# A change to a kernel

A Trainium2 kernel in raw Bass. Each change is traced through the code before it is run; then its result is given, and at the end why.

## The inputs

The reference program's inputs, by name, type and shape:

~~~text
x: float32 [3125, 64]
src: int32 [100000]
dst: int32 [100000]
edge_attr_64: float32 [100000, 64]
L0_gnn_Wq: float32 [64, 256]
L0_gnn_Wk: float32 [64, 256]
L0_gnn_Wv: float32 [64, 256]
L0_gnn_Wo: float32 [256, 64]
L0_gnn_gamma: float32 [64]
L0_gnn_beta: float32 [64]
L1_gnn_W0: float32 [3, 64, 64]
L1_gnn_b0: float32 [64]
L1_gnn_W1: float32 [3, 64, 64]
L1_gnn_b1: float32 [64]
L2_gnn_W1: float32 [64, 128]
L2_gnn_b1: float32 [128]
L2_gnn_ln_g: float32 [128]
L2_gnn_ln_b: float32 [128]
L2_gnn_W2: float32 [128, 64]
L2_gnn_b2: float32 [64]
L2_gnn_eps: float32 [1]
L3_gnn_fc_w: float32 [64, 64]
L3_gnn_attn_w: float32 [1, 128]
~~~

## The kernel

This version passes the check below. Parts that the changes do not touch are left out, as marked.

~~~python
from contextlib import ExitStack
import numpy as np
import concourse.bass as bass
import concourse.mybir as mybir
F32 = mybir.dt.float32
BF16 = mybir.dt.bfloat16
I32 = mybir.dt.int32
I16 = mybir.dt.int16
ALU = mybir.AluOpType
ACT = mybir.ActivationFunctionType
AX = mybir.AxisListType
P = 128
# ... lines 13 to 16 left out
NB = -(-N // P)
NP = NB * P
LAST = N - (NB - 1) * P
TP = 125
T = 8
GE = TP * T
G = E // GE
W = 40
NPW = NP + W
SP3 = 3
KW = SP3 * W
KEYS = NB * W
MAXWIN = -(-N // W)
IC = 62
assert P * IC > G * MAXWIN and G * GE == E and KEYS <= 1024
# ... lines 32 to 37 left out
class Own:
    def __init__(self, eng, sem, base=0):
        self.eng, self.sem, self.base, self.n = eng, sem, base, 0
    def did(self, ins):
        ins.then_inc(self.sem, 1)
        self.n += 1
        return self.n
    def settle(self, step=None):
        self.eng.wait_ge(self.sem, self.base + (step or self.n))
    def step(self, ins):
        self.did(ins)
        self.settle()
def over(ap, shape):
    return ap.unsqueeze(2).to_broadcast(shape)
def norm_steps(nc, own, src, out, tmp, st, width, relu, act_turn):
# ... lines 53 to 55 left out
    own.step(nc.vector.tensor_scalar(st[:, 1, 0:b], st[:, 0, 0:b], 1.0 / width, None, ALU.mult))
    own.step(nc.vector.tensor_tensor(out, src, over(st[:, 1, 0:b], full), ALU.subtract))
    own.step(nc.vector.tensor_tensor(tmp, out, out, ALU.mult))
    own.step(nc.vector.tensor_reduce(st[:, 0, 0:b], tmp, AX.X, ALU.add))
    own.step(nc.vector.tensor_scalar(st[:, 1, 0:b], st[:, 0, 0:b], 1.0 / width, EPS, ALU.mult, ALU.add))
    own.step(nc.vector.reciprocal(st[:, 2, 0:b], st[:, 1, 0:b]))
    act_turn()
    own.step(nc.vector.tensor_tensor(tmp, out, over(st[:, 3, 0:b], full), ALU.mult))
# ... lines 64 to 67 left out
def prepare(nc, I, S, sb, sem):
# ... lines 69 to 79 left out
    dg = carve(GE, I32)
    ramp = carve(KEYS, I32)
# ... lines 82 to 100 left out
    edges = carve(G * 3 * T).rearrange("p (g k t) -> p g k t", g=G, k=3)
    assert at[0] <= NB * NP
    q = {n: sem("p_" + n) for n in (
        "x", "src", "dst", "dgrp", "w", "const", "own", "ownp", "var", "root", "wdone", "wtp", "wt", "mk", "mkc",
        "tile", "nw", "cum", "items", "h", "htp", "ht", "r", "hi", "rem", "mid", "lo", "stored", "pads", "edges")}
    with nc.Block() as block:
        @block.sync
        def _(sp):
# ... lines 109 to 111 left out
            sp.dma_start(dg[0:G, :], I["dst"].rearrange("(g e) -> g e", g=G)).then_inc(q["dgrp"], 16)
            sp.dma_start(srcI[0:TP, :].rearrange("p (g t) -> p g t", t=T),
                         I["src"].rearrange("(g p t) -> p g t", p=TP, t=T)).then_inc(q["src"], 16)
            sp.dma_start(dstI[0:TP, :].rearrange("p (g t) -> p g t", t=T),
                         I["dst"].rearrange("(g p t) -> p g t", p=TP, t=T)).then_inc(q["dst"], 16)
# ... lines 117 to 119 left out
            sp.wait_ge(q["items"], 1)
            sp.dma_start(S.items.rearrange("(p c) k -> p (c k)", p=P), item.rearrange("p c k -> p (c k)")).then_inc(q["stored"], 16)
# ... lines 122 to 124 left out
            sp.wait_ge(q["lo"], NB)
            sp.dma_start(S.r3[0:NP].rearrange("(b p) s c -> p b (s c)", p=P), R3.rearrange("p b s c -> p b (s c)")).then_inc(q["stored"], 16)
            sp.wait_ge(q["edges"], 1)
            sp.dma_start(S.edges.rearrange("g p k t -> p g (k t)"), edges[0:TP].rearrange("p g k t -> p g (k t)")).then_inc(q["stored"], 16)
            sp.wait_ge(q["stored"], 80)
        @block.gpsimd
        def _(g):
            own = Own(g, q["ownp"])
            own.did(g.memset(S.ident[:, :], 0.0))
            own.did(g.memset(tri, 1.0))
            own.did(g.memset(shift, 0.0))
            g.iota(ramp, pattern=[[1, KEYS]], base=0, channel_multiplier=0).then_inc(q["const"], 1)
            g.iota(ibase, pattern=[[1, IC]], base=0, channel_multiplier=IC).then_inc(q["const"], 1)
            g.iota(w40, pattern=[[W, MAXWIN]], base=W, channel_multiplier=0).then_inc(q["const"], 1)
            g.iota(S.third[:, :], pattern=[[0, 1]], base=0, channel_multiplier=171).then_inc(q["const"], 1)
            own.settle()
            g.affine_select(out=S.ident[:, :], in_=S.ident[:, :], compare_op=ALU.not_equal, fill=1.0, base=0,
                            pattern=[[-1, P]], channel_multiplier=1).then_inc(q["const"], 1)
            g.affine_select(out=tri, in_=tri, compare_op=ALU.is_ge, fill=0.0, base=0,
                            pattern=[[1, P]], channel_multiplier=-1).then_inc(q["const"], 1)
            own.step(g.affine_select(out=shift, in_=shift, compare_op=ALU.not_equal, fill=1.0, base=-1,
                                     pattern=[[-1, P]], channel_multiplier=1))
            own.step(g.affine_select(out=shift, in_=shift, compare_op=ALU.not_equal, fill=-1.0, base=0,
# ... lines 148 to 152 left out
        def _(v):
            own = Own(v, q["own"])
# ... lines 155 to 157 left out
            own.did(v.memset(zero, 0.0))
            own.did(v.memset(S.hpT[:, :], 0.0))
            v.wait_ge(q["const"], 7)
            own.did(v.tensor_copy(S.ramp[:, :], ramp))
            own.did(v.tensor_copy(S.identb[:, :], S.ident[:, :]))
            own.step(v.tensor_scalar(S.third[:, :], S.third[:, :], 9, None, ALU.logical_shift_right))
            own.did(v.tensor_copy(S.thirdf[:, :], S.third[:, :]))
            v.wait_ge(q["dgrp"], 16)
            own.did(v.tensor_reduce(gm[0:G, 0:1], dg[0:G, :], AX.X, ALU.max))
            own.step(v.tensor_reduce(gm[0:G, 1:2], dg[0:G, :], AX.X, ALU.min))
            own.step(v.tensor_tensor(gm[0:G, 2:3], gm[0:G, 0:1], gm[0:G, 1:2], ALU.subtract))
# ... lines 169 to 171 left out
            v.tensor_copy(nwB[0:G, :], gm[0:G, 4:5].to_broadcast([G, P])).then_inc(q["nw"], 1)
            v.wait_ge(q["cum"], 1)
            own.step(v.tensor_tensor(gm[0:G, 5:6], S.bank[1][0:G, 0:1], gm[0:G, 4:5], ALU.subtract))
            own.step(v.scalar_tensor_tensor(gm[0:G, 6:7], gm[0:G, 5:6], -float(W), gm[0:G, 1:2], ALU.mult, ALU.add))
            v.tensor_copy(dB[0:G, :], gm[0:G, 6:7].to_broadcast([G, P])).then_inc(q["nw"], 1)
            own.did(v.tensor_copy(ends[:, 0:G], S.bank[0][:, 0:G]))
            v.wait_ge(q["cum"], 2)
            own.step(v.tensor_copy(jumps[:, 0:G + 1], S.bank[2][:, 0:G + 1]))
            own.did(v.tensor_copy(S.count[:, 0:1], ends[0:1, G - 1:G]))
            own.step(v.scalar_tensor_tensor(jumps[:, G - 1:G], ends[:, G - 1:G], -float(W), jumps[:, G - 1:G], ALU.mult, ALU.add))
            own.step(v.tensor_scalar(jumps[:, G - 1:G], jumps[:, G - 1:G], float(NP - W), None, ALU.add))
# ... lines 183 to 186 left out
            own.step(v.tensor_tensor(past, over(ifl, full), ends[:, 0:G].unsqueeze(1).to_broadcast(full), ALU.is_ge))
            own.step(v.tensor_reduce(gi, past, AX.X, ALU.add))
            own.step(v.tensor_tensor(moved, past, jumps[:, 0:G].unsqueeze(1).to_broadcast(full), ALU.mult))
            own.step(v.tensor_reduce(bi, moved, AX.X, ALU.add))
            own.did(v.tensor_scalar(item[:, :, 0], gi, float(G - 1), None, ALU.min))
            own.step(v.tensor_scalar(bi, bi, jumps[:, G:G + 1], None, ALU.add))
            v.scalar_tensor_tensor(item[:, :, 1], ifl, float(W), bi, ALU.mult, ALU.add).then_inc(q["items"], 1)
# ... lines 194 to 200 left out
            v.wait_ge(q["dst"], 16)
            own.step(v.tensor_scalar(shI, srcI, 7, None, ALU.arith_shift_right))
            own.did(v.tensor_copy(edges[:, :, 1, :], shI.rearrange("p (g t) -> p g t", t=T)))
            own.step(v.tensor_scalar(srcI, srcI, P - 1, None, ALU.bitwise_and))
            own.did(v.tensor_scalar(edges[:, :, 2, :], srcI.rearrange("p (g t) -> p g t", t=T), -1.0, None, ALU.mult))
            own.step(v.tensor_copy(edges[:, :, 0, :], dstI.rearrange("p (g t) -> p g t", t=T)))
            v.sem_inc(q["edges"], 1)
            for b in range(NB):
                r = S.bank[4 + b % 4][:, 0:H * D]
                v.wait_ge(q["hi"], b + 1)
                v.tensor_tensor(rest[:, b % 4, 0:H * D], r, R3[:, b, 0, :], ALU.subtract).then_inc(q["rem"], 1)
                v.wait_ge(q["mid"], b + 1)
                v.tensor_tensor(R3[:, b, 2, :], rest[:, b % 4, 0:H * D], R3[:, b, 1, :], ALU.subtract).then_inc(q["lo"], 1)
        @block.scalar
        def _(act):
            act.wait_ge(q["var"], 1)
            root(nc, st, NB).then_inc(q["root"], 1)
            for k in range(3):
                act.wait_ge(q["wtp"], k + 1)
                nc.scalar.activation(WT[0:D, k, :], S.bank[(3, 5, 6)[k]][0:D, 0:H * D],
                                     ACT.Copy, scale=D ** -0.5 if k == 0 else 1.0).then_inc(q["wt"], 1)
# ... lines 222 to 231 left out
                    act.copy(R3[:, c, 0, :], S.bank[4 + c % 4][:, 0:H * D]).then_inc(q["hi"], 1)
                    act.wait_ge(q["rem"], c + 1)
                    act.copy(R3[:, c, 1, :], rest[:, c % 4, 0:H * D]).then_inc(q["mid"], 1)
        @block.tensor
        def _(pe):
            pe.wait_ge(q["const"], 7)
            pe.wait_ge(q["nw"], 1)
            pe.matmul(S.bank[0][:, 0:G], nwB[0:G, :], tri[0:G, 0:G], start=True, stop=True)
            pe.matmul(S.bank[1][0:G, 0:1], tri[0:G, 0:G], nwB[0:G, 0:1], start=True, stop=True).then_inc(q["cum"], 1)
            pe.wait_ge(q["nw"], 2)
            pe.matmul(S.bank[2][:, 0:G + 1], dB[0:G, :], shift[0:G, 0:G + 1], start=True, stop=True).then_inc(q["cum"], 1)
            pe.wait_ge(q["w"], 64)
            for k in range(3):
                o = S.bank[(3, 5, 6)[k]][0:D, 0:H * D]
                for h in range(H):
                    mm = pe.transpose(o[:, h * D:(h + 1) * D], Wt[0:D, k, h * D:(h + 1) * D], S.ident[0:D, 0:D])
                mm.then_inc(q["wtp"], 1)
            pe.wait_ge(q["wt"], 3)
            for h in range(H):
                c = slice(h * D, (h + 1) * D)
                pe.matmul(S.bank[7][0:D, c], WT[0:D, 1, c], WT[0:D, 0, c], start=True, stop=True)
                mm = pe.matmul(S.bank[4][0:D, c], WT[0:D, 2, c], Wo[0:D, h, :], start=True, stop=True)
            mm.then_inc(q["mk"], 1)
            pe.wait_ge(q["mkc"], 2)
            pe.wait_ge(q["h"], 1)
            for b in range(NB + 1):
                if b < NB:
                    if b >= 2:
                        pe.wait_ge(q["ht"], b - 1)
                    pe.transpose(S.bank[1 + b % 2][0:D, 0:P], Hn[:, b, :], S.ident[:, :]).then_inc(q["htp"], 1)
                if b >= 1:
                    c = b - 1
                    pe.wait_ge(q["ht"], c + 1)
                    if c >= 4:
                        pe.wait_ge(q["rem"], c - 3)
                    pe.matmul(S.bank[4 + c % 4][:, 0:H * D], HT[0:D, c * P:(c + 1) * P], Mk[0:D, :],
                              start=True, stop=True).then_inc(q["r"], 1)
def attend(nc, I, S, sb, sem):
    HT = T // 2
    spot = sb("spot", [P, 2, 2], I32)
    idx = sb("idx", [P, 2, T], I32)
# ... lines 273 to 280 stand in the diff
    AO = sb("AO", [P, 2, HT, H, W], F32)
    edges = sb("edges", [P, 2, 3, T], F32)
    small = sb("small", [P, 6, T * H], F32)
    last = sb("last", [1, 1], I32)
    thr = sb("thr", [P, 1], F32)
    ones = sb("ones", [P, 1], F32)
    U = sb("U", [D, H * W], F32)
    dl, key, top = (small[0:TP, k, 0:T] for k in range(3))
    score, expo, attn = (small[0:TP, k, :] for k in range(3, 6))
    q = {n: sem("a_" + n) for n in (
        "spot0", "spot1", "edges0", "edges1", "idx0", "idx1", "rwin0", "rwin1", "dstrow", "zero", "pad", "spot_free", "window_free",
        "there", "lo", "squares", "lo_free", "hot", "hot_free", "scores", "scores_free", "soft", "expo", "attn", "ao", "ao_free", "carrier",
        "idx_free", "counted", "count_free", "u", "u_free", "zeros", "proj", "proj_free", "own")}
    got = [[sem(f"a_got{s}{t}") for t in range(T)] for s in range(2)]
    STEPS = 9
    half = NB * NP // 2
    def pairs_of(eng):
        return eng.value_load(S.count[0:1, 1:2], min_val=1, max_val=-(-G * MAXWIN // 2))
    with nc.Block() as block:
        @block.sync
        def _(sp):
            sp.wait_ge(q["pad"], 1)
            n = pairs_of(sp)
            with sp.Fori(0, n) as j:
                for s in range(2):
                    i = j * 2 + s
                    g = sp.value_load(S.items[bass.ds(i, 1), 0:1], min_val=0, max_val=G - 1)
                    b = sp.value_load(S.items[bass.ds(i, 1), 1:2], min_val=0, max_val=NP - W)
                    sp.wait_ge(q["spot_free"], i + 1)
                    sp.dma_start(spot[:, s, :], S.items[bass.ds(i, 1), :].to_broadcast([P, 2])).then_inc(q[f"spot{s}"], 16)
                    sp.wait_ge(q["lo"], i + 1)
                    sp.dma_start(edges[0:TP, s, :, :], S.edges[bass.ds(g, 1)].rearrange("g p k t -> p (g k) t")).then_inc(q[f"edges{s}"], 16)
                    sp.wait_ge(q["idx_free"], i + 1)
                    sp.dma_start(idx[0:TP, s, :], I["src"][bass.ds(g * GE, GE)].rearrange("(p t) -> p t", t=T)).then_inc(q[f"idx{s}"], 16)
                    sp.wait_ge(q["window_free"], i + 1)
                    sp.dma_start(rwin[:, s, :], S.r3[bass.ds(b, W)].rearrange("n s c -> (n s) c")).then_inc(q[f"rwin{s}"], 16)
# ... lines 317 to 322 stand in the diff
        def _(g):
            g.memset(idx[:, :, :], 0.0).then_inc(q["pad"], 1)
            g.memset(hsrc[:, 1, :, :], 0.0).then_inc(q["zeros"], 1)
            g.memset(AO[:, :, :, :, :], 0.0).then_inc(q["zeros"], 1)
            g.memset(ones[:, :], 1.0).then_inc(q["zeros"], 1)
            g.memset(S.A[:, half:2 * half].bitcast(F32), 0.0).then_inc(q["zero"], 1)
            g.sem_inc(q["ao"], 2)
            def gather(n, s, seen):
                g.wait_ge(q[f"idx{s}"], seen)
                for t in range(T):
                    if t % HT == 0:
                        g.wait_ge(q["ao_free"], 2 * n + t // HT + 1)
                        g.sem_inc(q["carrier"], 1)
                    g.indirect_dma_start(out=hsrc[:, s, t, :], out_offset=None, in_=S.h0[:, :],
                                         in_offset=bass.IndirectOffsetOnAxis(ap=idx[:, s, t:t + 1], axis=0)
                                         ).then_inc(got[s][t], 16)
            gather(0, 0, 16)
            shape = [TP, HT, H, W]
            n = pairs_of(g)
            with g.Fori(0, n) as j:
                for s in range(2):
                    i = j * 2 + s
                    gather(i + 1, 1 - s, j * 16 + 16 + 16 * s)
                    g.wait_ge(q["attn"], i + 1)
                    for hf in range(2):
                        t0 = hf * HT
                        g.tensor_tensor(AO[0:TP, hf, :, :, :], at[0:TP, t0:t0 + HT, :].unsqueeze(2).to_broadcast(shape),
                                        attn.rearrange("p (t h) -> p t h", h=H)[:, t0:t0 + HT, :].unsqueeze(3).to_broadcast(shape),
                                        ALU.mult).then_inc(q["ao"], 1)
            for t in range(T):
                g.wait_ge(got[0][t], n * 16 + 16)
        @block.vector
        def _(v):
            v.sem_inc(q["spot_free"], 2)
            v.sem_inc(q["there"], 1)
            v.sem_inc(q["scores_free"], 2)
            v.sem_inc(q["proj_free"], 1)
            v.sem_inc(q["count_free"], 2)
            v.sem_inc(q["idx_free"], 2)
            first = Own(v, q["own"])
# ... lines 363 to 372 stand in the diff
                    def keys(t0, t1):
                        for t in range(t0, t1):
                            v.wait_ge(q["hot_free"], T * i + t + 1)
                            v.tensor_scalar(hot[0:TP, t % 4, :], S.ramp[0:TP, :], key[:, t:t + 1], None,
                                            ALU.is_equal).then_inc(q["hot"], 1)
                    def products(hf):
                        v.wait_ge(q["scores"], 2 * i + hf + 1)
                        for t in range(HT):
                            v.wait_ge(got[s][HT * hf + t], j * 16 + 16)
                        v.tensor_tensor(prod[0:TP, :].rearrange("p (t h f) -> p t h f", t=HT, h=H),
                                        S.ps[0:TP, hf * 1024:(hf + 1) * 1024].rearrange("p (t h f) -> p t h f", t=HT, h=H),
                                        hsrc[0:TP, s, HT * hf:HT * (hf + 1), :].unsqueeze(2).to_broadcast(four),
                                        ALU.mult).then_inc(q["scores_free"], 1)
                    def sums(hf):
                        v.wait_ge(q["scores_free"], 2 * i + hf + 3)
                        return own.did(v.tensor_reduce(score[:, hf * HT * H:(hf + 1) * HT * H],
                                                       prod[0:TP, :].rearrange("p (c f) -> p c f", f=D), AX.X, ALU.add))
                    def add_counts(k):
# ... lines 391 to 412 stand in the diff
                    sums(0)
                    keys(4, 6)
                    own.settle()
                    products(1)
                    v.sem_inc(q["idx_free"], 1)
                    keys(6, 8)
                    summed = sums(1)
                    v.wait_ge(q["ao"], 2 * i + 2)
# ... lines 421 to 427 stand in the diff
                    own.settle(topped)
                    v.tensor_tensor(s4, s4, over(top, [TP, T, H]), ALU.subtract).then_inc(q["soft"], 1)
                    add_counts(1)
                    v.wait_ge(q["proj"], i + 2)
                    v.tensor_tensor(S.hpT[:, bass.ds(before, W)], S.hpT[:, bass.ds(before, W)], S.ps[0:D, 3584:3584 + W],
                                    ALU.add).then_inc(q["proj_free"], 1)
                    v.wait_ge(q["expo"], i + 1)
                    own.step(v.tensor_reduce(top, e4, AX.X, ALU.add))
                    own.step(v.reciprocal(top, top))
                    v.tensor_tensor(a4, e4, over(top, [TP, T, H]), ALU.mult).then_inc(q["attn"], 1)
                    assert own.n == STEPS + s, (own.n, s)
            n = pairs_of(v)
            b = v.value_load(last[0:1, 0:1], min_val=0, max_val=NP - W)
            v.wait_ge(q["proj"], n * 2 + 2)
            v.tensor_tensor(S.hpT[:, bass.ds(b, W)], S.hpT[:, bass.ds(b, W)], S.ps[0:D, 3584:3584 + W], ALU.add)
        @block.scalar
        def _(act):
            act.sem_inc(q["u_free"], 1)
            act.sem_inc(q["lo"], 2)
            act.wait_ge(q["zeros"], 3)
            def bring_sums(n):
# ... lines 449 to 472 stand in the diff
            pe.wait_ge(q["zeros"], 3)
            def weigh(n, hf, s):
                if hf == 0:
                    pe.wait_ge(q["u_free"], n + 1)
                pe.wait_ge(q["ao"], 2 * n + hf + 1)
                for t in range(hf * HT, hf * HT + HT):
                    mm = pe.matmul(S.ps[0:D, 3072:3072 + H * W], hsrc[0:TP, s, t, :],
                                   AO[0:TP, hf, t % HT, :, :].rearrange("p h w -> p (h w)"),
                                   start=(t == 0), stop=(t == T - 1))
                mm.then_inc(q["ao_free"], 1)
                if hf == 1:
                    pe.wait_ge(q["ao_free"], 2 * n + 4)
                    pe.sem_inc(q["u"], 1)
            def project(n):
                pe.wait_ge(q["u_free"], n + 2)
                pe.wait_ge(q["proj_free"], n + 1)
                pe.sem_inc(q["carrier"], 1)
                for h in range(H):
                    mm = pe.matmul(S.ps[0:D, 3584:3584 + W], S.Mo[:, h * D:(h + 1) * D], U[:, h * W:(h + 1) * W],
                                   start=(h == 0), stop=(h == H - 1))
                mm.then_inc(q["proj"], 1)
            n = pairs_of(pe)
            with pe.Fori(0, n) as j:
                for s in range(2):
                    i = j * 2 + s
                    pe.wait_ge(q["there"], i + 2)
                    pe.wait_ge(q[f"rwin{s}"], j * 16 + 16)
                    for t in range(T):
# ... lines 501 to 507 stand in the diff
                    pe.wait_ge(q["lo"], i + 3)
# ... lines 509 to 517 stand in the diff
                            pe.sem_inc(q["window_free"], 1)
                        if t in (1, 3):
                            weigh(i, t // 2, 1 - s)
                    pe.wait_ge(q["hot_free"], T * i + T + 4)
                    pe.sem_inc(q["lo_free"], 1)
                    pe.sem_inc(q["counted"], 1)
                    project(i)
            for hf in range(2):
                weigh(n * 2, hf, 1)
            project(n * 2)
def turn(nc, I, S, sb, sem):
    f3 = [P, NB, D]
    X, Hn, Y, tmp = (sb(n, f3, F32)[:, :, :] for n in ("t_x", "t_h", "t_y", "t_tmp"))
    st = sb("t_st", [P, 4, NB], F32)[:, :, :]
    deg = sb("t_deg", [P, 4, NB], F32)
    gam = sb("t_gam", [P, 2, D], F32)
    ones = sb("t_ones", [P, 1], BF16)
    q = {n: sem("t_" + n) for n in (
        "x", "h", "gam", "own", "pair", "pair_free_v", "pair_free_a", "hpt", "hpt_free", "one", "var", "root", "turned",
        "deg", "rdeg", "rootd", "store", "stored", "var2", "root2", "hdone", "pads", "all", "row", "rowc")}
    steps = (NB - 1) // 2
    assert NB % 2 == 1 and steps % 6 == 0
    def block_at(r, c):
        return S.A[:, bass.ds(r * NP + c * P, P)]
    with nc.Block() as block:
        @block.sync
        def _(sp):
            sp.dma_start(Hn, S.h0.rearrange("(b p) f -> p b f", p=P)).then_inc(q["h"], 16)
            sp.wait_ge(q["pads"], 1)
            sp.dma_start(X[:, 0:NB - 1, :], I["x"][0:(NB - 1) * P, :].rearrange("(b p) f -> p b f", p=P)).then_inc(q["x"], 16)
            sp.dma_start(X[0:LAST, NB - 1, :], I["x"][(NB - 1) * P:N, :]).then_inc(q["x"], 16)
            sp.dma_start(gam[:, 0, :], I["L0_gnn_gamma"].unsqueeze(0).to_broadcast([P, D])).then_inc(q["gam"], 16)
            sp.dma_start(gam[:, 1, :], I["L0_gnn_beta"].unsqueeze(0).to_broadcast([P, D])).then_inc(q["gam"], 16)
            sp.wait_ge(q["store"], 1)
            sp.dma_start(S.xs.rearrange("(b p) f -> p b f", p=P), X).then_inc(q["stored"], 16)
            sp.wait_ge(q["hdone"], 1)
            sp.dma_start(S.hs.rearrange("(b p) f -> p b f", p=P), Hn).then_inc(q["stored"], 16)
            sp.wait_ge(q["stored"], 32)
        @block.tensor
        def _(pe):
            for b in range(NB):
                if b % 8 == 0 and b >= 16:
                    pe.wait_ge(q["hpt_free"], b // 8 - 1)
                mm = pe.transpose(S.ps[:, 3072 + 512 * (b // 8 % 2) + D * (b % 8):3072 + 512 * (b // 8 % 2) + D * (b % 8) + D],
# ... lines 562 to 582 left out
            for n in range(7):
# ... lines 584 to 586 left out
                for j in range(NB):
                    mm = pe.matmul(S.bank[n % 6][0:1, 0:w], ones[:, :], S.A[:, j * NP + 512 * n:j * NP + 512 * n + w],
# ... lines 589 to 621 left out
        def _(v):
            own = Own(v, q["own"])
            v.sem_inc(q["pair_free_v"], 3)
            v.memset(X[:, NB - 1, :], 0.0).then_inc(q["pads"], 1)
            own.did(v.memset(ones[:, :], 1.0))
# ... lines 627 to 648 left out
            row = lambda k: gam[:, k, :].unsqueeze(1).to_broadcast(f3)
            own.step(v.tensor_tensor(tmp, tmp, row(0), ALU.mult))
# ... lines 651 to 657 left out
            own.did(v.tensor_tensor(tb[:, 0:NB - 1, :], S.A[:, 0:(NB - 1) * (NP + P)].rearrange("p (b n) -> p b n", n=NP + P)[:, :, 0:P],
                                    S.identb[:, :].unsqueeze(1).to_broadcast(wide), ALU.mult))
            own.step(v.tensor_tensor(tb[:, NB - 1, :], S.A[:, (NB - 1) * (NP + P):NB * NP], S.identb[:, :], ALU.mult))
            own.step(v.tensor_reduce(deg[:, 3, :], tb, AX.X, ALU.add))
            v.wait_ge(q["turned"], 1)
            own.step(v.tensor_tensor(deg[:, 0, :], S.bank[7][:, 0:NB], deg[:, 3, :], ALU.subtract))
# ... lines 664 to 668 left out
            own.step(v.tensor_tensor(S.dinv[:, 0, :], deg[:, 2, :], deg[:, 0, :], ALU.mult))
            own.did(v.tensor_scalar(S.dinv[:, 1, :], S.dinv[:, 0, :], 2.0, None, ALU.mult))
            own.step(v.tensor_tensor(S.dinv[:, 2, :], S.dinv[:, 0, :], deg[:, 3, :], ALU.mult))
def split3(nc, own, src, parts):
    v = nc.vector
    own.step(v.tensor_copy(parts[:, :, 0, :], src))
    own.step(v.tensor_tensor(src, src, parts[:, :, 0, :], ALU.subtract))
    own.step(v.tensor_copy(parts[:, :, 1, :], src))
    own.step(v.tensor_tensor(parts[:, :, 2, :], src, parts[:, :, 1, :], ALU.subtract))
# ... lines 678 to 704 left out
def chebyshev(nc, I, S, sb, sem):
# ... lines 706 to 712 left out
    bias = sb("c_b", [P, 2, D], F32)
# ... lines 714 to 719 left out
    with nc.Block() as block:
        @block.sync
        def _(sp):
            sp.dma_start(T0, S.hs.rearrange("(b p) f -> p b f", p=P)).then_inc(q["h"], 16)
            sp.dma_start(X, S.xs.rearrange("(b p) f -> p b f", p=P)).then_inc(q["x"], 16)
            for k, (w, b) in enumerate(((I["L1_gnn_W0"], I["L1_gnn_b0"]), (I["L1_gnn_W1"], I["L1_gnn_b1"]))):
                sp.dma_start(Wc[:, k, :, :], w.rearrange("k i o -> i k o")).then_inc(q["w"], 16)
                sp.dma_start(bias[:, k, :], b.unsqueeze(0).to_broadcast([P, D])).then_inc(q["w"], 16)
            sp.wait_ge(q["zeros"], 1)
            for a in range(NACC):
                sp.dma_start(S.acc[a].rearrange("(p b) f -> p b f", p=P),
                             zeros[:, 0:D].unsqueeze(1).to_broadcast([P, ACCR // P, D])).then_inc(q["stored"], 16)
# ... lines 732 to 739 left out
        def _(pe):
            for c in range(2):
                for k in range(2):
                    p = props[2 * c + k]
                    pe.wait_ge(q["ready"], 2 * c + k + 1)
                    with pe.Fori(0, NB // UN) as i:
                        for m in range(UN):
                            pe.wait_ge(p["free"], i * UN + m + 1)
                            for j in range(NB):
                                mm = pe.matmul(S.bank[m][:, 0:SP3 * D], S.A[:, bass.ds(i * (UN * P) + (j * NP + m * P), P)],
# ... lines 750 to 761 left out
        def _(v):
            own = Own(v, q["own"])
            v.memset(zeros[:, :], 0.0).then_inc(q["zeros"], 1)
            v.wait_ge(q["h"], 16)
            for c in range(2):
                for k, (src, out) in enumerate(((T0, T1), (T1, T2))):
                    p = props[2 * c + k]
                    v.sem_inc(p["free"], UN)
                    own.step(v.tensor_tensor(tmp, src, over(S.dinv[:, 0, :], f3), ALU.mult))
# ... lines 771 to 774 left out
                    with v.Fori(0, NB // UN) as i:
                        mine = Own(v, p["own"], i * (UN * 3))
                        for m in range(UN):
                            b = i * UN + m
                            cols = bass.ds(i * (UN * D) + m * D, D)
# ... lines 780 to 783 left out
                            mine.step(v.scalar_tensor_tensor(red[:, m % 2, :], sf[:, cols], S.dinv[:, 2, bass.ds(b, 1)],
                                                             red[:, m % 2, :], ALU.mult, ALU.subtract))
                            if k == 0:
                                mine.step(v.tensor_scalar(of[:, cols], red[:, m % 2, :], S.dinv[:, 0, bass.ds(b, 1)], None, ALU.mult))
                            else:
                                mine.step(v.scalar_tensor_tensor(of[:, cols], red[:, m % 2, :], S.dinv[:, 1, bass.ds(b, 1)],
                                                                 T0.rearrange("p b f -> p (b f)")[:, cols], ALU.mult, ALU.subtract))
# ... lines 791 to 793 left out
                for b in range(NB):
                    v.wait_ge(lins[c]["lin"], b + 1)
                    own.step(v.tensor_tensor(T0[:, b, :], S.bank[4 + b % 2][:, 0:D], bias[:, c, :], ALU.add))
# ... lines 797 to 808 left out
def messages(nc, I, S, sb, sem):
    spot = sb("m_spot", [P, 2, 2], I32)
    scol = sb("m_scol", [P, 2, T], I32)
    dcol = sb("m_dcol", [P, 2, T], I32)
    dstrow = sb("m_dstrow", [KW, GE], I32)
    srcrow = sb("m_srcrow", [TP, GE], I32)
    hwin = sb("m_hwin", [KW, 2, D], BF16)
    feat = sb("m_feat", [TP, 2, T, D], F32)
    there = sb("m_there", [KW, 2, GE], BF16)
    same = sb("m_same", [TP, 2, T, TP], F32)
    before = sb("m_before", [P, TP], F32)
# ... lines 820 to 824 left out
    small = sb("m_small", [P, 6, T], F32)
    spare = sb("m_spare", [P, 1], F32)
    sparei = sb("m_sparei", [P, T], I32)
    thr = sb("m_thr", [P, 1], F32)
    dl, inside, cnt, gap, ge0 = (small[0:TP, k, :] for k in range(5))
    valid = sb("m_valid", [TP, 2, T], F32)
    q = {n: sem("m_" + n) for n in (
        "spot0", "spot1", "scol0", "scol1", "dcol0", "dcol1", "hwin0", "hwin1", "feat0", "feat1", "dstrow", "srcrow",
        "cols_free", "dstrow_free", "srcrow_free", "window_free", "feat_free", "there", "near", "near_free", "x", "x_free",
# ... lines 834 to 836 left out
    STEPS = 13
    def pairs_of(eng):
        return eng.value_load(S.count[0:1, 1:2], min_val=1, max_val=-(-G * MAXWIN // 2))
    with nc.Block() as block:
        @block.sync
        def _(sp):
            with sp.Fori(0, pairs_of(sp)) as j:
                for s in range(2):
                    i = j * 2 + s
                    g = sp.value_load(S.items[bass.ds(i, 1), 0:1], min_val=0, max_val=G - 1)
                    b = sp.value_load(S.items[bass.ds(i, 1), 1:2], min_val=0, max_val=NP - W)
                    sp.wait_ge(q["cols_free"], i + 1)
                    sp.dma_start(spot[:, s, :], S.items[bass.ds(i, 1), :].to_broadcast([P, 2])).then_inc(q[f"spot{s}"], 16)
                    sp.dma_start(dcol[0:TP, s, :], I["dst"][bass.ds(g * GE, GE)].rearrange("(p t) -> p t", t=T)).then_inc(q[f"dcol{s}"], 16)
                    sp.dma_start(scol[0:TP, s, :], I["src"][bass.ds(g * GE, GE)].rearrange("(p t) -> p t", t=T)).then_inc(q[f"scol{s}"], 16)
                    sp.wait_ge(q["window_free"], i + 1)
                    sp.dma_start(hwin[:, s, :], S.h3[bass.ds(b, W)].rearrange("n s f -> (n s) f")).then_inc(q[f"hwin{s}"], 16)
                    sp.wait_ge(q["feat_free"], i + 1)
                    sp.dma_start(feat[:, s, :, :], I["edge_attr_64"][bass.ds(g * GE, GE), :].rearrange("(p t) f -> p t f", t=T)).then_inc(q[f"feat{s}"], 16)
                    sp.wait_ge(q["dstrow_free"], i + 1)
                    sp.dma_start(dstrow[:, :], I["dst"][bass.ds(g * GE, GE)].unsqueeze(0).to_broadcast([KW, GE])).then_inc(q["dstrow"], 16)
                    sp.wait_ge(q["srcrow_free"], i + 1)
                    sp.dma_start(srcrow[:, :], I["src"][bass.ds(g * GE, GE)].unsqueeze(0).to_broadcast([TP, GE])).then_inc(q["srcrow"], 16)
        @block.gpsimd
        def _(g):
            g.iota(sparei[:, :], pattern=[[0, T]], base=NP, channel_multiplier=1).then_inc(q["const"], 1)
# ... lines 863 to 865 left out
            g.affine_select(out=before[:, :], in_=before[:, :], compare_op=ALU.is_gt, fill=0.0, base=0,
                            pattern=[[-1, TP]], channel_multiplier=1).then_inc(q["const2"], 1)
            for a in range(NACC):
                g.indirect_dma_start(out=S.acc[a], out_offset=bass.IndirectOffsetOnAxis(ap=sparei[:, 0:1], axis=0),
# ... lines 870 to 874 left out
            with g.Fori(0, n) as j:
                for s in range(2):
# ... lines 877 to 879 left out
                    for t in range(T):
# ... lines 881 to 884 left out
                        g.indirect_dma_start(out=S.acc[t % NACC], out_offset=bass.IndirectOffsetOnAxis(ap=to[:, s, t:t + 1], axis=0),
# ... lines 886 to 890 left out
        def _(v):
# ... lines 892 to 894 left out
            first = Own(v, q["own"])
            first.did(v.tensor_copy(spare[:, :], sparei[:, 0:1]))
            first.did(v.tensor_copy(to[:, :, :], sparei[:, :].unsqueeze(1).to_broadcast([P, 2, T])))
            v.wait_ge(q["const2"], 1)
            with v.Fori(0, pairs_of(v)) as j:
                for s in range(2):
                    i = j * 2 + s
                    own = Own(v, q["own"], i * STEPS + 2)
                    v.wait_ge(q[f"spot{s}"], j * 16 + 16)
                    own.did(v.tensor_scalar(thr[0:KW, :], S.thirdf[0:KW, :], spot[0:KW, s, 1:2], None, ALU.add))
                    v.wait_ge(q[f"dcol{s}"], j * 16 + 16)
                    own.step(v.tensor_scalar(dl, dcol[0:TP, s, :], spot[0:TP, s, 1:2], None, ALU.subtract))
                    own.step(v.tensor_scalar(ge0, dl, 0.0, None, ALU.is_ge))
                    v.wait_ge(q["msg_free"], i + 1)
                    own.did(v.scalar_tensor_tensor(valid[:, s, :], dl, float(W), ge0, ALU.is_lt, ALU.mult))
                    v.wait_ge(q["window_free"], i + 1)
                    v.wait_ge(q["dstrow"], i * 16 + 16)
                    own.step(v.tensor_scalar(there[:, s, :], dstrow[:, :], thr[0:KW, :], None, ALU.is_equal))
                    v.sem_inc(q["dstrow_free"], 1)
                    v.sem_inc(q["there"], 1)
# ... lines 915 to 918 left out
                    own.step(v.tensor_tensor(same[:, s, :, :], srcrow[:, :].rearrange("k (p t) -> k t p", t=T),
                                             over(scol[0:TP, s, :], full), ALU.is_equal))
                    v.sem_inc(q["srcrow_free"], 1)
                    v.sem_inc(q["same"], 1)
                    own.step(v.tensor_tensor(junk[:, :, :], same[:, s, :, :], before[0:TP, :].unsqueeze(1).to_broadcast(full), ALU.mult))
# ... lines 924 to 927 left out
                    own.did(v.tensor_tensor(xin[:, :, :], S.bank[s][0:TP, :].rearrange("p (t f) -> p t f", t=T),
# ... lines 929 to 933 left out
                    own.step(v.tensor_scalar(gap, scol[0:TP, s, :], -1.0, spare[0:TP, :], ALU.mult, ALU.add))
                    own.step(v.tensor_tensor(gap, gap, cnt, ALU.mult))
# ... lines 936 to 939 left out
                    assert own.n == STEPS, own.n
        @block.scalar
        def _(act):
            act.sem_inc(q["x_free"], 1)
            act.sem_inc(q["msg_free"], 2)
            with act.Fori(0, pairs_of(act)) as j:
                for s in range(2):
# ... lines 947 to 949 left out
                    for t in range(T):
                        op = nc.scalar.activation(msg[:, s, t, :], xin[:, t, :], ACT.Relu, scale=valid[:, s, t:t + 1])
# ... lines 952 to 959 left out
        def _(pe):
            pe.sem_inc(q["window_free"], 2)
            pe.sem_inc(q["same_free"], 2)
            pe.sem_inc(q["sum_free"], 2)
            with pe.Fori(0, pairs_of(pe)) as j:
                for s in range(2):
                    i = j * 2 + s
                    pe.wait_ge(q["there"], i + 1)
                    pe.wait_ge(q[f"hwin{s}"], j * 16 + 16)
                    pe.wait_ge(q["near_free"], i + 1)
                    for t in range(T):
                        mm = pe.matmul(S.bank[s][0:TP, t * D:(t + 1) * D],
                                       there[:, s, :].rearrange("k (p t) -> k t p", t=T)[:, t, :], hwin[:, s, :],
# ... lines 973 to 975 left out
                    pe.sem_inc(q["window_free"], 1)
# ... lines 977 to 985 left out
def mlp(nc, I, S, sb, sem):
# ... lines 987 to 993 left out
    rows = sb("l_rows", [P, 3, 2 * D], F32)
# ... lines 995 to 1004 left out
    with nc.Block() as block:
        @block.sync
        def _(sp):
            by = "(b p) f -> p b f"
            sp.dma_start(Hm, S.h2.rearrange(by, p=P)).then_inc(q["h"], 16)
            sp.dma_start(eps[:, :], I["L2_gnn_eps"].unsqueeze(0).to_broadcast([P, 1])).then_inc(q["h"], 16)
# ... lines 1011 to 1015 left out
            for k, r in enumerate((I["L2_gnn_b1"], I["L2_gnn_ln_g"], I["L2_gnn_ln_b"])):
                sp.dma_start(rows[:, k, :], r.unsqueeze(0).to_broadcast([P, 2 * D])).then_inc(q["w"], 16)
            sp.dma_start(b2[:, :], I["L2_gnn_b2"].unsqueeze(0).to_broadcast([P, D])).then_inc(q["w"], 16)
# ... lines 1019 to 1057 left out
        def _(v):
            own = Own(v, q["own"])
            v.wait_ge(q["h"], 32)
            v.wait_ge(q["acc"], 16 * NACC)
            own.did(v.tensor_tensor(accs[0], accs[0], accs[1], ALU.add))
            own.step(v.tensor_tensor(accs[2], accs[2], accs[3], ALU.add))
            own.step(v.tensor_tensor(accs[0], accs[0], accs[2], ALU.add))
            own.step(v.scalar_tensor_tensor(accs[0], Hm, eps[:, :], accs[0], ALU.mult, ALU.add))
# ... lines 1066 to 1068 left out
            for b in range(NB):
                v.wait_ge(lins[0]["lin"], b + 1)
                v.tensor_tensor(Y[:, b, :], S.bank[4 + b % 2][:, 0:2 * D], rows[:, 0, :], ALU.add).then_inc(lins[0]["lin_used"], 1)
# ... lines 1072 to 1078 left out
            row = lambda k: rows[:, k, :].unsqueeze(1).to_broadcast([P, NB, 2 * D])
            own.step(v.tensor_tensor(tmp, tmp, row(1), ALU.mult))
# ... lines 1081 to 1084 left out
            own.step(v.tensor_tensor(X, X, b2[:, :].unsqueeze(1).to_broadcast(f3), ALU.add))
# ... lines 1086 to 1097 left out
def gat(nc, I, S, sb, sem, out):
# ... lines 1099 to 1117 left out
    with nc.Block() as block:
        @block.sync
        def _(sp):
            sp.dma_start(qrow[:, :], S.es.unsqueeze(0).to_broadcast([P, NP])).then_inc(q["es"], 16)
            sp.dma_start(Z[:, :, :], S.z.rearrange("(b p) f -> p b f", p=P)).then_inc(q["z"], 16)
            with sp.Fori(0, NB - 1) as j:
                sp.wait_ge(q["x_free"], j + 1)
                sp.dma_start(xb[:, :], S.x3[bass.ds(j * P, P), :]).then_inc(q["x"], 16)
                sp.wait_ge(q["ob"], j + 1)
                sp.dma_start(out[bass.ds(j * P, P), :], ob[:, :]).then_inc(q["out"], 16)
# ... lines 1128 to 1135 left out
        def _(v):
            own = Own(v, q["own"])
# ... lines 1138 to 1143 left out
            own.step(v.tensor_scalar(c[:, 1:2], c[:, 0:1], -1.0, 1.0, ALU.mult, ALU.add))
            own.step(v.tensor_scalar(qrow[:, :], qrow[:, :], c[:, 1:2], None, ALU.add))
            v.wait_ge(q["z"], 16)
            own.step(v.tensor_scalar(edc[:, :], Z[:, :, D + 1], c[:, 1:2], None, ALU.subtract))
# ... lines 1148 to 1150 left out
            def greatest(mine, j, k):
                a, n = CUT[k] * P, size(k)
                mine.did(v.scalar_tensor_tensor(mask[:, 0:n], S.A[:, bass.ds(j * NP + a, n)], 1.0, qrow[:, a:a + n],
                                                ALU.min, ALU.mult))
                return lambda: mine.step(v.tensor_reduce(c[:, 4 + k:5 + k], mask[:, 0:n], AX.X, ALU.max))
            def bound(mine, j):
                v.wait_ge(q["top_free"], j + 1)
                mine.did(v.tensor_copy(c[:, 11:12], edc[:, bass.ds(j, 1)]))
                mine.step(v.tensor_reduce(c[:, 8:9], c[:, 4:4 + NC], AX.X, ALU.max))
                mine.step(v.tensor_tensor(c[:, 12:13], c[:, 8:9], c[:, 11:12], ALU.add))
                mine.step(v.scalar_tensor_tensor(c[:, 12:13], c[:, 12:13], 0.01, c[:, 12:13], ALU.mult, ALU.max))
                mine.did(v.tensor_tensor(c[:, 9:10], c[:, 11:12], c[:, 12:13], ALU.subtract))
                mine.step(v.scalar_tensor_tensor(c[:, 10:11], c[:, 11:12], 0.01, c[:, 12:13], ALU.mult, ALU.subtract))
# ... lines 1164 to 1172 left out
            def finish(mine, j):
                v.wait_ge(q["num"], j + 1)
                num = S.bank[6]
                mine.step(v.tensor_scalar(c[:, 12:13], num[:, D:D + 1], 0.0, None, ALU.is_equal))
# ... lines 1177 to 1180 left out
                mine.step(v.scalar_tensor_tensor(ob[:, :], num[:, 0:D], c[:, 14:15], xb[:, :], ALU.mult, ALU.add))
# ... lines 1182 to 1184 left out
            mine = Own(v, q["own2"])
            for k in range(NC):
                reduced = greatest(mine, 0, k)
                mine.settle()
                reduced()
            bound(mine, 0)
            def weights(mine, j, last_block):
                for k in range(NC):
                    reduced = greatest(mine, j + 1, k)
                    greater(j, k)
                    mine.settle()
# ... lines 1196 to 1200 left out
            with v.Fori(0, NB - 2) as j:
                mine = Own(v, q["own2"], j * (BOUND + END) + 2 * BOUND)
                weights(mine, j + 1, True)
                assert mine.n == BOUND + END
            mine = Own(v, q["own2"], NB * BOUND + (NB - 2) * END)
# ... lines 1206 to 1210 left out
        def _(act):
            act.sem_inc(q["top_free"], 1)
            act.wait_ge(q["ready"], 1)
            def exponentials(j, k):
# ... lines 1215 to 1219 left out
                nc.scalar.activation(low[:, k % 2, 0:n], prob[:, k, 0:n], ACT.Exp, bias=c[:, 10:11], scale=0.01).then_inc(q["mid"], 1)
                act.wait_ge(q["mid"], j * NC + k + 1)
                nc.scalar.activation(prob[:, k, 0:n], prob[:, k, 0:n], ACT.Exp, bias=c[:, 9:10]).then_inc(q["prob"], 1)
# ... lines 1223 to 1245 left out
        def _(g):
            with g.Fori(0, NB) as j:
                for k in range(NC):
                    a, n = CUT[k] * P, size(k)
                    g.wait_ge(q["high"], j * NC + k + 3)
                    g.tensor_tensor(prob[:, k, 0:n], prob[:, k, 0:n], S.A[:, bass.ds(j * NP + a, n)], ALU.mult).then_inc(q["weigh"], 1)
# ... lines 1252 to 1284 left out
def build(nc, I, out):
    with ExitStack() as ctx:
        def sb_in(stack):
            return lambda name, shape, dt: stack.enter_context(nc.sbuf_tensor(name, shape, dt))
# ... lines 1289 to 1295 left out
        S = Shared()
        S.A = keep("A", [P, NB * NP], BF16)
        S.ident = keep("ident", [P, P], F32)
        S.identb = keep("identb", [P, P], BF16)
        S.count = keep("count", [1, 3], I32)
        S.third = keep("third", [P, 1], I32)
        S.thirdf = keep("thirdf", [P, 1], F32)
        S.dinv = keep("dinv", [P, 3, NB], F32)
        S.ps = ctx.enter_context(nc.psum_tensor("ps", [P, 4096], F32))
        S.bank = [S.ps[:, 512 * k:512 * (k + 1)] for k in range(8)]
        S.items = dram("items", [P * IC, 2], I32)
        S.h0, S.xs, S.hs, S.x2, S.h2 = (dram(n, [NP, D]) for n in ("h0", "x1", "h1", "x2", "h2"))
        S.edges = dram("edge_table", [G, TP, 3, T])
        S.r3 = dram("r3", [NPW, SP3, H * D], BF16)
        S.h3 = dram("h3", [NPW, SP3, D], BF16)
        S.acc = [dram(f"acc{a}", [ACCR, D]) for a in range(NACC)]
        S.x3 = dram("x3", [NP, D])
        S.z = dram("z", [NP, D + 2])
        S.es = dram("es", [NP])
        with ExitStack() as layer0:
# ... lines 1316 to 1318 left out
            S.ramp = more("ramp", [P, KEYS], I16)
# ... lines 1320 to 1332 left out
_INS = ['x', 'src', 'dst', 'edge_attr_64', 'L0_gnn_Wq', 'L0_gnn_Wk', 'L0_gnn_Wv', 'L0_gnn_Wo', 'L0_gnn_gamma',
# ... lines 1334 to 1350 left out
~~~

## The check

Each version is built for the chip and then run in the instruction-level simulator with its race detector on. The run must end, and the outputs must be finite and agree with the reference within bounds. A version can fail by a data race, a semaphore race, a deadlock, NaN or inf, wrong values, a read of memory that it has not written, or a refusal by the build. The simulator fills memory that was never written with NaN and refuses most reads of bytes that still belong to an earlier tile.

## Change 1, to the kernel above

~~~diff
--- before.py
+++ after.py
@@ -273,8 +273,8 @@
     dstrow = sb("dstrow", [KW, GE], I32)
     rwin = sb("rwin", [KW, 2, H * D], BF16)
     hsrc = sb("hsrc", [P, 2, T, D], F32)
-    there = sb("there", [KW, 2, GE], BF16)
-    lo = sb("lo", [P, T, P], BF16)
+    there = sb("there", [KW, GE], BF16)
+    lo = sb("lo", [P, 2, T, P], BF16)
     hot = sb("hot", [P, 4, KEYS], BF16)
     prod = sb("prod", [P, HT * H * D], F32)
     at = sb("at", [P, T, W], BF16)
@@ -317,6 +317,12 @@
                     sp.wait_ge(q["there"], i + 1)
                     sp.dma_start(dstrow[:, :], I["dst"][bass.ds(g * GE, GE)].unsqueeze(0).to_broadcast([KW, GE])).then_inc(q["dstrow"], 16)
             g = sp.value_load(S.items[bass.ds(n * 2, 1), 0:1], min_val=0, max_val=G - 1)
+            sp.wait_ge(q["spot_free"], n * 2 + 1)
+            sp.dma_start(spot[:, 0, :], S.items[bass.ds(n * 2, 1), :].to_broadcast([P, 2])).then_inc(q["spot0"], 16)
+            sp.wait_ge(q["lo"], n * 2 + 1)
+            sp.dma_start(edges[0:TP, 0, :, :], S.edges[bass.ds(g, 1)].rearrange("g p k t -> p (g k) t")).then_inc(q["edges0"], 16)
+            sp.wait_ge(q["there"], n * 2 + 1)
+            sp.dma_start(dstrow[:, :], I["dst"][bass.ds(g * GE, GE)].unsqueeze(0).to_broadcast([KW, GE])).then_inc(q["dstrow"], 16)
             sp.wait_ge(q["idx_free"], n * 2 + 1)
             sp.dma_start(idx[0:TP, 0, :], I["src"][bass.ds(g * GE, GE)].rearrange("(p t) -> p t", t=T)).then_inc(q["idx0"], 16)
         @block.gpsimd
@@ -363,10 +369,21 @@
             first.step(v.memset(last[:, :], 0.0))
             v.memset(S.A[:, 0:half].bitcast(F32), 0.0).then_inc(q["zero"], 1)
             v.wait_ge(q["zero"], 2)
+            def place(own, n, s, seen):
+                v.wait_ge(q[f"spot{s}"], seen)
+                own.did(v.tensor_scalar(thr[0:KW, :], S.thirdf[0:KW, :], spot[0:KW, s, 1:2], None, ALU.add))
+                v.wait_ge(q[f"edges{s}"], seen)
+                own.did(v.tensor_scalar(dl, edges[0:TP, s, 0, :], spot[0:TP, s, 1:2], None, ALU.subtract))
+                v.wait_ge(q["window_free"], n + 2)
+                v.wait_ge(q["dstrow"], n * 16 + 16)
+                own.settle()
+                v.tensor_scalar(there[:, :], dstrow[:, :], thr[0:KW, :], None, ALU.is_equal).then_inc(q["there"], 1)
+                own.did(v.scalar_tensor_tensor(key, dl, float(NB), edges[0:TP, s, 1, :], ALU.mult, ALU.add))
+            place(first, 0, 0, 16)
             with v.Fori(0, pairs_of(v)) as j:
                 for s in range(2):
                     i = j * 2 + s
-                    own = Own(v, q["own"], j * (2 * STEPS + 1) + s * STEPS + 1)
+                    own = Own(v, q["own"], j * (2 * STEPS + 1) + s * STEPS + 4)
                     th = "p (t h) -> p t h"
                     four = [TP, HT, H, D]
                     s4, e4, a4 = (x.rearrange(th, h=H) for x in (score, expo, attn))
@@ -391,22 +408,13 @@
                         part = S.A[:, :].rearrange("p (b n) -> p b n", b=NB)[:, :, bass.ds(b + k * (W // 2), W // 2)]
                         seen = S.ps[:, 2048 + 512 * k:2048 + 512 * k + KEYS // 2].rearrange("p (w b) -> p b w", b=NB)
                         v.tensor_tensor(part, part, seen, ALU.add).then_inc(q["count_free"], 1)
-                    v.wait_ge(q[f"spot{s}"], j * 16 + 16)
-                    own.did(v.tensor_scalar(thr[0:KW, :], S.thirdf[0:KW, :], spot[0:KW, s, 1:2], None, ALU.add))
-                    v.wait_ge(q[f"edges{s}"], j * 16 + 16)
-                    placed = own.did(v.tensor_scalar(dl, edges[0:TP, s, 0, :], spot[0:TP, s, 1:2], None, ALU.subtract))
                     b = v.value_load(spot[0:1, s, 1:2], min_val=0, max_val=NP - W)
                     if s == 0:
                         before, b0 = v.value_load(last[0:1, 0:1], min_val=0, max_val=NP - W), b
                     else:
                         before = b0
                         own.did(v.tensor_copy(last[:, :], spot[0:1, s, 1:2]))
-                    v.wait_ge(q["window_free"], i + 1)
-                    v.wait_ge(q["dstrow"], i * 16 + 16)
-                    own.settle(placed)
-                    v.tensor_scalar(there[:, s, :], dstrow[:, :], thr[0:KW, :], None, ALU.is_equal).then_inc(q["there"], 1)
-                    keyed = own.did(v.scalar_tensor_tensor(key, dl, float(NB), edges[0:TP, s, 1, :], ALU.mult, ALU.add))
-                    own.settle(keyed)
+                    v.wait_ge(q["own"], own.base)
                     keys(0, 2)
                     products(0)
                     keys(2, 4)
@@ -421,7 +429,7 @@
                     own.did(v.tensor_tensor(at[0:TP, :, :], S.ramp[0:TP, 0:W].unsqueeze(1).to_broadcast([TP, T, W]),
                                             over(dl, [TP, T, W]), ALU.is_equal))
                     v.sem_inc(q["spot_free"], 1)
-                    own.settle(summed)
+                    place(own, i + 1, 1 - s, j * 16 + 16 + 16 * s)
                     topped = own.did(v.tensor_reduce(top, s4, AX.X, ALU.max))
                     v.wait_ge(q["counted"], i + 1)
                     add_counts(0)
@@ -449,24 +457,27 @@
                 act.wait_ge(q["u"], n + 1)
                 act.wait_ge(q["proj"], n + 1)
                 act.copy(U[:, :], S.ps[0:D, 3072:3072 + H * W]).then_inc(q["u_free"], 1)
+            def rows(n, s, seen):
+                act.wait_ge(q[f"edges{s}"], seen)
+                act.wait_ge(q["lo_free"], n + 1)
+                for t in range(T):
+                    op = nc.scalar.activation(lo[0:TP, s, t, :], S.ramp[0:TP, 0:P], ACT.Square, bias=edges[0:TP, s, 2, t:t + 1])
+                op.then_inc(q["squares"], 1)
+                act.wait_ge(q["squares"], n + 1)
+                nc.scalar.activation(lo[0:TP, s, :, :], lo[0:TP, s, :, :], ACT.Relu, bias=ones[0:TP, :], scale=-1.0).then_inc(q["lo"], 1)
+            rows(0, 0, 16)
             with act.Fori(0, pairs_of(act)) as j:
                 for s in range(2):
                     i = j * 2 + s
-                    act.wait_ge(q[f"edges{s}"], j * 16 + 16)
-                    act.wait_ge(q["lo_free"], i + 1)
-                    for t in range(T):
-                        op = nc.scalar.activation(lo[0:TP, t, :], S.ramp[0:TP, 0:P], ACT.Square, bias=edges[0:TP, s, 2, t:t + 1])
-                    op.then_inc(q["squares"], 1)
-                    act.wait_ge(q["squares"], i + 1)
-                    nc.scalar.activation(lo[0:TP, :, :], lo[0:TP, :, :], ACT.Relu, bias=ones[0:TP, :], scale=-1.0).then_inc(q["lo"], 1)
                     bring_sums(i)
+                    rows(i + 1, 1 - s, j * 16 + 16 + 16 * s)
                     act.wait_ge(q["soft"], i + 1)
                     nc.scalar.activation(expo, score, ACT.Exp).then_inc(q["expo"], 1)
             bring_sums(pairs_of(act) * 2)
         @block.tensor
         def _(pe):
             pe.sem_inc(q["window_free"], 2)
-            pe.sem_inc(q["lo_free"], 1)
+            pe.sem_inc(q["lo_free"], 2)
             pe.sem_inc(q["hot_free"], 4)
             pe.sem_inc(q["ao_free"], 2)
             pe.sem_inc(q["proj"], 1)
@@ -501,7 +512,7 @@
                         if t % HT == 0:
                             pe.wait_ge(q["scores_free"], 2 * i + t // HT + 1)
                         mm = pe.matmul(S.ps[0:TP, t * 256:(t + 1) * 256],
-                                       there[:, s, :].rearrange("k (p t) -> k t p", t=T)[:, t, :], rwin[:, s, :],
+                                       there[:, :].rearrange("k (p t) -> k t p", t=T)[:, t, :], rwin[:, s, :],
                                        start=True, stop=True, skip_group_check=True)
                         if t % HT == HT - 1:
                             mm.then_inc(q["scores"], 1)
@@ -509,9 +520,9 @@
                     pe.wait_ge(q["count_free"], 2 * i + 2)
                     for t in range(T):
                         pe.wait_ge(q["hot"], T * i + t + 1)
-                        pe.matmul(S.ps[:, 2048:2048 + 500], lo[0:TP, t, :], hot[0:TP, t % 4, 0:500],
+                        pe.matmul(S.ps[:, 2048:2048 + 500], lo[0:TP, s, t, :], hot[0:TP, t % 4, 0:500],
                                   start=(t == 0), stop=(t == T - 1))
-                        pe.matmul(S.ps[:, 2560:2560 + 500], lo[0:TP, t, :], hot[0:TP, t % 4, 500:1000],
+                        pe.matmul(S.ps[:, 2560:2560 + 500], lo[0:TP, s, t, :], hot[0:TP, t % 4, 500:1000],
                                   start=(t == 0), stop=(t == T - 1)).then_inc(q["hot_free"], 1)
                         if t == 1:
                             pe.wait_ge(q["scores"], 2 * i + 2)
~~~

### Trace

1. The hunks in order.
   - Allocation: `there` loses its slot axis (`[KW, GE]`), and `lo` gains one (`[P, 2, T, P]`).
   - sync tail: after the loop it loads `spot[:,0]`, `edges[..,0]` and `dstrow` for item 2n, with waits on `spot_free`, `lo` and `there`.
   - vector: new `place`, a prologue call `place(first,0,0,16)`, and the own base changes from +1 to +4.
   - vector body: the head block is removed and replaced by `v.wait_ge(q["own"], own.base)`. `place(own, i+1, ...)` replaces `own.settle(summed)`.
   - scalar: `rows` runs one item ahead, with a prologue call.
   - tensor: `lo_free` starts at 2, and `there` and `lo` are indexed accordingly.

2. Space. `there` shrinks by GE = 1000 bf16, so 2000 bytes per partition. `lo` grows by 8*128*2 = 2048 bytes. The net is +48 bytes, plus padding. The total cannot be formed from the printed lines; growth is small.

3. Own counts. Before the loop, `first` has done n=1 (the memset of `last`; the old base was +1). `place` has three did calls: thr, dl, key. So first.n = 4, matching base +4.
   Old did calls per item at s=0: thr, dl, key, sums(0), sums(1), at, topped, the reduce step and the reciprocal step, so 9 = STEPS. At s=1 the `last` copy makes 10 = STEPS + 1.
   New at s=0: sums(0), sums(1), at, thr, dl, key, topped, reduce, reciprocal = 9. With s=1 it is 10. The assert holds. The pair stride 2*9+1 = 19 equals 9+10, and the s=1 base j*19+13 equals 4+9. Counts close.

4. Prologue ordering on the vector queue. In `place`, thr and dl are did; the settle waits for base+n = 3. Then `there` reads thr and key reads dl. Key makes 4. The loop head waits own >= own.base = 4, so key is complete before `keys(0, 2)`. At s=1, base 13 covers all of item 0's steps. On the s=1 path the `last` copy is did before that wait and counts 14. Can that copy meet the wait for 13 in place of another step? The last did calls of item 0 were step calls, which waited for their own count, so all 13 were in already. Each sem wait is met only by ordered increments there.

5. Settle inside the loop `place`. At s=0 own.n: sums(0)=1, sums(1)=2, at=3, thr=4, dl=5, settle to base+5. Here `dl` is rewritten while `at` (count 3) reads `over(dl,...)`. Is the write after the read ordered? Both run on the Vector engine, and `at` is issued first with no wait that covers it before dl's write. The engine is strict FIFO, and the Trainium skill's Vector page says the next operation does not start until the pipeline empties; its measured same-engine hazard is a read after a write, not a write after a read. The old code likewise wrote `dl` for item i+1 only after later waits had covered `at`. Now there is a write of dl just behind a read of dl. The simulator's detector may or may not treat an in-order engine's WAR as a race. The kernel has comparable pairs: `norm_steps` uses steps throughout, but `keys` reads key[:, t] and `products` writes `prod`: `products(1)` writes prod after `own.settle()` of sums(0). That settle is explicit, yet `products(1)` follows sums(0)'s read, and it also writes prod only after keys; that settle hints at caution. Other printed pairs: in `split3`, `own.step` everywhere. In `greatest`, did on mask followed by `greater`. A printed same-engine WAR without wait: `bound` does `mine.did(c[:,9:10])` reading c[:,12:13], then steps; no overwrite.
   A cleaner pair is in the passing old head: `v.tensor_scalar(there[:, s])` reads thr and increments `there`, not own; next item's thr write follows after many waits.

6. `thr` rewrite in `place`: the last reader is `there` for item i, issued a whole item earlier. PE's `scores` follows `there`, and vector waits on `scores` in products, so it is complete.
   `key` rewrite: last read by `keys(6,8)`. Those tensor_scalar calls increment `hot`. Are they covered before key is rewritten? Key follows the settle over dl, and waits: `window_free >= n+2` with n=i+1, so i+3. Tensor starts it at 2 and adds one at the shown `pe.sem_inc(q["window_free"], 1)` under the t==1-like branch, so i+3 means item i's scores are done; that does not cover hot 6 and 7. `summed` is waited through the settle, and it was issued after keys(6,8) on the same FIFO engine; its completion follows theirs. So key's WAR closes by in-order completion of a later instruction.

7. So the remaining pair is `at` reading dl, then `v.sem_inc(q["spot_free"], 1)`, then `place`. Note first that `v.sem_inc(spot_free)` releases `spot[s]`, while `place` reads `spot[1-s]`, a distinct slot. In `place` thr, and waits on `spot{1-s}` and `edges{1-s}`, precede dl; none covers `at`. If the race detector accepts in-order execution on one engine for write after read, it closes. Evidence in unchanged code: `own.step(v.reciprocal(top, top))` is in place; `s4 - top` reads top with increment `soft`, then `e4` reduce writes top after `expo`, which waits soft. In `messages`, `valid` is did. In `prepare`, `shI` reads srcI under step. `bound` writes c[:,11:12] by did while the last earlier `c[:,11:12]` read was a step. `gm` writes are to separate columns. `own.did(v.tensor_copy(S.count[:, 0:1], ends...))` then a write of jumps: separate. In `prepare`, `edges[:, :, 1]` did reads shI, not rewritten. No printed precedent decides it, but FIFO with the pipeline flush supports order.

8. Is `dl` overwritten before any other reader? Item i's dl readers are the `at` step and the key step only, both earlier. Fine. `at` itself is read by gpsimd after `attn`, later.

9. `there` single slot. `place(i+1)` writes it after `window_free >= i+3`. Tensor increments window_free after item i's score matmuls: the branch at t==1 first waits `scores >= 2i+2`, meaning both halves complete. So item i's reads of `there` are done. Tensor reads item i+1 after `there >= i+2`: start 1, prologue 2, so item 0 waits 2. For i=1 it waits 3, which place(1) supplies. Closes.
   For n=0 in the prologue, `window_free >= 2` is met by PE's opening increment. `dstrow >= 16`: sync waits `there >= 1` for item 0, met by the initial one.

10. sync waits. Item i+1: `spot_free >= i+2`: start 2, one per item after `at`. Slot s=(i+1)%2 was last read by item i-1, whose increment makes i+2; but the reader that matters, thr and dl in place(i-1), ran even earlier. The Vector `value_load` of spot also precedes. `sem_inc` is a sequencer instruction: does `at`'s completion matter? `last` copies spot[0:1,1] early, and settles cover it. Closes.
    `lo >= i+2` before edges slot reload: start 2, `lo` of item i-1 makes i+2. Vector's key for item i-1 reads edges slot too; is it done? The spot wait i+2 follows item i-1's settles past its base. Closes.
    dstrow: `there >= i+2` means item i's compare done, since prologue gives 2 at item 0. Closes.

11. Tail. For item 2n, sync waits `spot_free >= 2n+1`, `lo >= 2n+1`, `there >= 2n+1`: all below final counts. place(2n) runs inside the last trip at s=1 with seen = (n-1)*16+32 = 16n+16, and spot0 gets n+1 loads, so 16n+16. `lo_free >= n+1` in rows: start 2, rows(i+1) waits i+2, supplied by item i-1. No cycle. S.items row 2n exists: the old tail read it. `key` is finite; b range is not needed.
    `there` for item 2n needs `window_free >= 2n+2`... place(i+1) with i=2n-1 waits 2n+2 = start 2 plus 2n items. Closes.

12. Scalar cross-check. Vector place(i+1) needs edges{1-s}, which needs `lo >= i+2`, met by rows(i-1). rows(i+1) follows bring_sums(i), needing u and proj of the earlier item, not soft(i). PE waits `lo >= i+3`, item i's rows. `expo` still follows soft. No deadlock. `squares >= n+1` exact, single producer. `lo` slot reuse: PE's lo_free follows the wait on hot_free T*i+T+4. Closes.

13. The removed `own.settle(summed)`: `topped` reads s4. place's settle waits for base+5, covering sums. Closes.

14. Forecast: the riskiest new access is the write of `dl` right behind `at`'s read, closed by Vector's in-order queue; all counts agree, so a pass is likelier, a data race being the leading alternative.

Verdict before the run: it passes the check (chance of passing: 77 in 100).

### Result

The version failed with a data race.

~~~text
RaceCondition: Single-core race (core 0)
WRITE(small) without proper synchronization with prior op READ(small) which is DVE instruction #117, but this WRITE is only synchronized with DVE instructions through #113.
Prior Instruction I-1076 : DVE TensorTensor wait:S[a_ao]>=R[DVE_tmp_1054] out=[dt.bfloat16@at_set:[[320, 125], [1, 320]]] in=[dt.int16@ramp_set:[[1000, 125], [0, 8], [1, 40]], dt.float32@small_set:[[192, 125], [1, 8], [0, 40]]] op=AluOpType.is_equal  update:S[a_own]++1
Current Instruction I-1081 : DVE TensorScalarPtr wait:S[a_edges1]>=R[DVE_tmp_1024] out=[dt.float32@small_set:[[192, 125], [1, 8]]] in=[dt.float32@edges_set+24:[[48, 125], [1, 8]], dt.int32@spot_set+3:[[4, 125], [1, 1]]] op0=AluOpType.subtract reverse0=False op1=AluOpType.bypass reverse1=False apply_transpose=False is_tensor_scalar_addr=False is_scalar_tensor_tensor=False is_tensor_tensor_scan=False negate_second_output=False  update:S[a_own]++1
~~~

## Trying a fix

Step 5 found this pair and step 7 left it open. I-1076, DVE #117, is `at` reading `dl`; I-1081 is `place` rewriting `dl`, synchronized only through #113. The `own.did` on `thr` supplies no wait; the repair needs one covering `at` before `dl` is written.

~~~diff
--- before.py
+++ after.py
@@ -372,5 +372,5 @@
             def place(own, n, s, seen):
                 v.wait_ge(q[f"spot{s}"], seen)
-                own.did(v.tensor_scalar(thr[0:KW, :], S.thirdf[0:KW, :], spot[0:KW, s, 1:2], None, ALU.add))
+                own.step(v.tensor_scalar(thr[0:KW, :], S.thirdf[0:KW, :], spot[0:KW, s, 1:2], None, ALU.add))
                 v.wait_ge(q[f"edges{s}"], seen)
                 own.did(v.tensor_scalar(dl, edges[0:TP, s, 0, :], spot[0:TP, s, 1:2], None, ALU.subtract))
~~~

At s=0 the step on `thr` waits for base+4, which includes `at` at base+3, before `dl` is written; s=1 is alike, one higher. `step` adds one increment just as `did` does, so bases and the assert stand. `key` stays behind the second settle, which also covers `keys(6, 8)`. The wait needs only Vector instructions already issued, so it adds no cycle. The remaining risk is a second fault in the single `there` slot or the tail loads. Chance of passing: 88 in 100.

The patched version passed the check.

The pass bears out that this write lacked a wait; the patched version was not run on a chip. The `step` cures the pair, since its count includes `at`. It orders slightly more than needed: the `dl` write now also waits for `thr`, in the opening call too. The early `place`, the single `there` and the tail loads stay.

## Why change 1 failed

The rule comes from the message: between a compute instruction's read and a later write on the Vector engine, the checker wants a wait that is met only once the reader has completed, or an explicit drain. The wait may count the reader itself or, as with `key` in step 6, a later compute instruction of that engine. Before the change the `dl` write stood at the next item's head, behind `own.step` waits that counted past `at`.

For a chip the harm is unclear: the Trainium skill's VectorE page measures stale read-after-write without a semaphore and says that a next operation that is not held starts earlier, while this pair is a write after a read.

The trace in hindsight. Steps 5 and 7 reached the exact pair and left open whether the detector accepts engine order. Step 14 closed it with "Vector's in-order queue", which was assumed: strict FIFO is issue order. The pipeline flush that steps 5 and 7 lean on was stated too broadly, for the same VectorE page adds that a next operation that is not held starts earlier.

The printed code pointed the other way. `Own.settle` exists for waits on an engine's own semaphore, and `own.settle()` stands between `sums(0)`, which reads `prod`, and `products(1)`, which writes it. Step 5 took that settle as a hint of caution and noted that the old code wrote `dl` only after waits had covered `at`. Step 7 passed over both when it found that no printed precedent decides the matter.

Step 6 is sound where this pair was not: `key` is written after a settle on `own`, which counts `sums(1)`, issued after `keys(6, 8)`. The pass of the patched version, which adds no wait on `hot`, agrees. The counts in steps 3, 4 and 9 to 12 stand, except that in step 9 the wait `there >= i+2` belongs to item i, not item i+1, as its own examples show.

To carry over. When a write is moved up behind a read of the same buffer on one Vector queue, find, between the two, an explicit drain or the semaphore wait that counts the completion of the reader or of an instruction ordered after it. On that queue, issue order alone does not satisfy this checker.
